# A change to a kernel

A Trainium2 kernel in raw Bass. Each change is traced through the code before it is run; then its result is given, and at the end why.

## The inputs

The reference program's inputs, by name, type and shape:

~~~text
x: float32 [3125, 256]
src: int32 [50000]
dst: int32 [50000]
edge_weight: float32 [50000]
L0_gnn_W_self: float32 [256, 256]
L0_gnn_W_neigh: float32 [256, 256]
L0_gnn_bias: float32 [256]
L0_ffn_ln_w: float32 [256]
L0_ffn_ln_b: float32 [256]
L0_ffn_W: float32 [256, 256]
L0_ffn_b: float32 [256]
~~~

## The kernel

This version passes the check below. Parts that the changes do not touch are left out, as marked.

~~~python
from contextlib import ExitStack
import concourse.bass as bass
from concourse import mybir
F32 = mybir.dt.float32
F16 = mybir.dt.float16
I32 = mybir.dt.int32
ALU = mybir.AluOpType
ACT = mybir.ActivationFunctionType
AX_X = mybir.AxisListType.X
def gnn_ffn_kernel(nc, x, src, dst, edge_weight, w_self, w_neigh, gnn_bias, ln_w, ln_b, w_ffn, b_ffn, out):
    N, C = x.shape
    E = src.shape[0]
    STEPS = 30
    LN_EPS = 1e-5
    EPS_WSUM = 1e-8
    EPS_NORM = 1e-12
    Y_SCALE = 100.0
    P = 112
    PJ = P // 4
    NT = -(-N // P)
    KC = C // 128
    GT = 4
    NG = NT // GT
    B = GT * P
    PA = 96
    PB = N // NT
    REST = N - PB * NT
    W = 64
    W_SHIFT = 6
    EG = 256
    RQ = 98
    GROUPS = 2 * RQ
    LAST = E - (GROUPS - 1) * EG
    SPAN = 3200
    SHIFT = 0.25
    RING = 28
    RG = RING // 2
    SEG = 4
    SEGS = RING // SEG
    BODIES = GROUPS // RG
    assert GT == 4 and NG == 7 and SPAN >= N + W and SPAN >= NT * P and NT == NG * GT and C == 256 and 0 < LAST <= EG
    assert GROUPS % RG == 0 and RING % SEG == 0 and 1 << W_SHIFT == W and PA < PB == P - 1 and NT == 2 * BODIES
    ln1_dram = nc.dram_tensor("ln1_scratch", [NT * P, C], F32, kind="Internal").ap()
    with ExitStack() as ctx:
        def sb(name, shape, dt=F32):
            return ctx.enter_context(nc.sbuf_tensor(name, shape, dt))
        def sem(name):
            return ctx.enter_context(nc.semaphore(name))
        x_sb = sb("x_sb", [P, NT, C])
        y_sb = sb("y_sb", [P, NT, C])
        work_all = sb("work", [128, NT, C])
        work = work_all[0:P, :, :]
        gath = sb("gath", [128, RING, C])
        row_slot = sb("row_slot", [P, 2, C])
        lnT = sb("lnT", [128, 2, KC, P])
        numT = sb("numT", [128, KC, SPAN])
        iota_f = sb("iota_f", [128, SPAN])
        gath_flat = gath[:, :, :].rearrange("p r c -> p (r c)")
        uT = gath_flat[:, 0:2 * KC * B].rearrange("p (r k n) -> p r k n", r=2, k=KC)
        sqT = gath_flat[:, 2 * KC * B:4 * KC * B].rearrange("p (r k n) -> p r k n", r=2, k=KC)
        loT = gath_flat[:, 4 * KC * B:RING * C].bitcast(F16)[:, 0:NG * KC * B].rearrange(
            "p (g k n) -> p g k n", g=NG, k=KC)
        hiT = iota_f[:, :].bitcast(F16)[:, 0:NG * KC * B].rearrange("p (g k n) -> p g k n", g=NG, k=KC)
        sT = numT[:, :, :].rearrange("p k n -> p (k n)")[:, 0:NG * KC * B].rearrange("p (g k n) -> p g k n", g=NG, k=KC)
        hnT = work_all[:, :, :].rearrange("p t c -> p (t c)")[:, 0:NG * KC * B].rearrange(
            "p (g k n) -> p g k n", g=NG, k=KC)
        small_i = sb("small_i", [128, 2, EG], I32)
# ... lines 68 to 78 left out
        idx = sb("idx", [128, RING], I32)
# ... lines 80 to 106 left out
        rstd = sb("rstd", [P, NT])
# ... lines 108 to 110 left out
        shift = sb("shift", [P, NT])
# ... lines 112 to 114 left out
        eps4 = sb("eps4", [128, GT])
        ZB = 4
        ps = ctx.enter_context(nc.psum_tensor("ps", [128, 8, 512], F32))
        psA = ps[:, 0:3, :]
        psB = ps[:, 3:8, :]
        psN = ps[:, 4:8, :]
        psZ = ps[:, 0:4, :]
        psF = ps[:, 4:6, :]
        psS = ps[:, 6, 0:128]
        s_dst = sem("dst_loaded")
        s_src = sem("src_loaded")
        s_wts = sem("edge_weights_loaded")
        s_x = [sem(f"x_loaded_{g}") for g in range(NG)]
        s_xe = sem("x_last_partitions_loaded")
        s_par = sem("parameters_loaded")
        s_ident = sem("ident_made")
        s_cst = sem("constants_made")
        s_touch = sem("touch_made")
        s_dve = sem("vector_chain")
# ... lines 134 to 138 left out
        s_ln1 = sem("ln1_made")
        s_ln1v = sem("ln1_last_group_made")
        s_ln1w = sem("ln1_in_dram")
# ... lines 142 to 145 left out
        s_row = sem("row_slot_filled")
        s_xT = sem("ln1_transposed")
        s_xTe = sem("ln1T_evicted")
        s_self = sem("self_product")
        s_selfe = sem("self_summed")
        s_idx = sem("indices_ready")
        s_g = [sem(f"gathered_{r}") for r in range(RING)]
        s_oh = sem("onehot_ready")
        s_go = sem("gathers_go")
        s_win = sem("window_product")
        s_num = sem("window_added")
        s_pad = sem("padding_made")
        s_xoh = sem("extra_onehot_ready")
        s_xwin = sem("extra_window_product")
        s_xnum = sem("extra_window_added")
        s_rw = sem("weight_sums_inverted")
        s_norm = sem("norms_ready")
        s_sum = sem("residual_and_stats")
        s_rstd1 = sem("first_rstd_ready")
# ... lines 165 to 196 left out
        K_LAST = STEPS * NG
        K_END = K_LAST + NG
        UNROLL = 2 * NG
        FOLDED = KC + 3 + 4 * KC
        LEAD = 2
        NA = 5
        BIAS_AT = (2, 3, 4, 5, K_LAST - 5, K_LAST - 3, K_LAST - 1)
        LASTG = (REST - 1) // GT
        def rows_of(g):
            return slice(g * GT, (g + 1) * GT)
        def row_blocks(dram):
            return dram[0:PB * NT, :].rearrange("(p t) c -> p t c", t=NT)
        def last_partition(dram):
            return dram[PB * NT:N, :].rearrange("(a t) c -> a t c", a=1)
        def ffn_slots(slot, eng, layer_step=None):
            if layer_step:
                for i in range(NG):
# ... lines 214 to 221 left out
            for q in range(K_LAST - NG + 1, K_END):
                slot(q, q)
        def lagged(q, d):
            return not isinstance(q, int) or 0 <= q - d < K_LAST
        def wait_block(eng, s, q, d):
            if not isinstance(q, int) or q - d >= 0:
                eng.wait_ge(s, q - d + 1 if isinstance(q, int) else q + (1 - d))
        def stats_of(r, row):
            return stats[:, r, :].rearrange("p (b y) -> p b y", y=32)[:, :, row]
        RUNS = [(0, BODIES, 2)]
        TRANSPOSE_AT, PRODUCT_AT, SUM_AT = (2, 9), (4, 11), (5, 12)
        def load_edges(eng, table, tile, s):
            full = table[0:RQ * EG].rearrange("(r k) -> r k", k=EG)
            eng.dma_start(tile[0:RQ, 0, :], full).then_inc(s, 16)
            rest = table[RQ * EG:(GROUPS - 1) * EG].rearrange("(r k) -> r k", k=EG)
            eng.dma_start(tile[0:PA, 1, :], rest[0:PA, :]).then_inc(s, 16)
            eng.dma_start(tile[PA:RQ - 1, 1, :], rest[PA:RQ - 1, :]).then_inc(s, 16)
            tail = table[(GROUPS - 1) * EG:E].rearrange("(a k) -> a k", a=1)
            eng.dma_start(tile[RQ - 1:RQ, 1, 0:LAST], tail).then_inc(s, 16)
        def fill_edges(eng, table, tile, s):
            fill = table[E - (EG - LAST):E].rearrange("(a k) -> a k", a=1)
            eng.dma_start(tile[RQ - 1:RQ, 1, LAST:EG], fill).then_inc(s, 16)
        @block.sync
        def _(sp):
            for g in range(NG):
                sp.dma_start(x_sb[0:PA, rows_of(g), :], row_blocks(x)[0:PA, rows_of(g), :]).then_inc(s_x[g], 16)
            load_edges(sp, dst, small_i, s_dst)
            fill_edges(sp, dst, small_i, s_dst)
            sp.wait_ge(s_dve, 1)
            load_edges(sp, edge_weight, rows_w, s_wts)
            for m, w in enumerate((w_self, w_neigh, w_ffn)):
                sp.dma_start(w_raw[:, m, :, :], w.rearrange("(k p) c -> p k c", p=128)).then_inc(s_par, 16)
            sp.dma_start(lnw_bc[:], ln_w.rearrange("(a c) -> a c", a=1).broadcast_to([128, C])).then_inc(s_par, 16)
            sp.dma_start(bias_bc[:], gnn_bias.rearrange("(a c) -> a c", a=1).broadcast_to([P, C])).then_inc(s_par, 16)
            sp.dma_start(bff_bc[:], b_ffn.rearrange("(a c) -> a c", a=1).broadcast_to([P, C])).then_inc(s_par, 16)
            sp.dma_start(lnb_col[:], ln_b.rearrange("(k p) -> p k", p=128), allow_slow_non_contiguous=True).then_inc(s_par, 16)
            sp.dma_start(bff_col[:], b_ffn.rearrange("(k p) -> p k", p=128), allow_slow_non_contiguous=True).then_inc(s_par, 16)
            ln1_out = ln1_dram.rearrange("(p t) c -> p t c", t=NT)
            for g in range(NG):
                if g < NA:
                    sp.wait_ge(s_ln1, (g + 1) * GT)
                else:
                    sp.wait_ge(s_ln1v, (g - NA + 1) * GT)
                sp.dma_start(ln1_out[:, rows_of(g), :], work[:, rows_of(g), :]).then_inc(s_ln1w, 16)
            for g in range(NG):
                sp.wait_ge(s_res, 2 * g + 2)
                sp.dma_start(row_blocks(out)[0:PA, rows_of(g), :], x_sb[0:PA, rows_of(g), :]).then_inc(s_out, 16)
                sp.dma_start(row_blocks(out)[PA:PB, rows_of(g), :], x_sb[PA:PB, rows_of(g), :]).then_inc(s_out, 16)
                if g == LASTG:
                    sp.dma_start(last_partition(out), x_sb[PB:P, 0:REST, :]).then_inc(s_out, 16)
            sp.wait_ge(s_out, 16 * (2 * NG + 1))
            sp.wait_ge(s_ln1w, 16 * NG)
        @block.gpsimd
        def _(pool):
            nc.gpsimd.memset(ident[:], 0.0).then_inc(s_pool, 1)
            pool.wait_ge(s_pool, 1)
            nc.gpsimd.affine_select(out=ident[:], in_=ident[:], compare_op=ALU.not_equal, fill=1.0, base=0,
                                    pattern=[[-1, 128]], channel_multiplier=1).then_inc(s_ident, 1)
            nc.gpsimd.memset(neighT[:, :, C:C + 1], 1.0 / (SHIFT * C)).then_inc(s_cst, 1)
            nc.gpsimd.iota(iota_f[:], pattern=[[1, SPAN]], base=0, channel_multiplier=0,
                           allow_small_or_imprecise_dtypes=True).then_inc(s_cst, 1)
            nc.gpsimd.memset(mhalf[:], -0.5).then_inc(s_cst, 1)
            nc.gpsimd.memset(eps4[:], LN_EPS).then_inc(s_eps, 1)
            pool.wait_ge(s_cst, 3)
            for g in range(NG):
                rows = rows_of(g)
                pool.wait_ge(s_var, g + 1)
                nc.gpsimd.tensor_tensor(rstd[:, rows], var[:, rows], mhalf[0:P, :], ALU.pow).then_inc(s_rec0, 1)
                pool.wait_ge(s_rec0, 2 * g + 1)
                nc.gpsimd.tensor_tensor(sd[:, rows], mv[:, rows, 0], rstd[:, rows], ALU.mult).then_inc(s_rec0, 1)
                pool.wait_ge(s_rec0, 2 * g + 2)
                nc.gpsimd.tensor_scalar(shift[:, rows], sd[:, rows], -1.0, SHIFT, ALU.mult, ALU.add).then_inc(s_rec, 1)
            pool.wait_ge(s_ln1w, 16 * NG)
            with pool.Fori(0, BODIES) as i:
                for seg in range(SEGS):
                    pool.wait_ge(s_idx, i * SEGS + (seg + 1))
                    pool.sem_inc(s_go, 1)
                    for r in range(seg * SEG, (seg + 1) * SEG):
                        nc.gpsimd.indirect_dma_start(
                            out=gath[:, r, :], out_offset=None, in_=ln1_dram[:, :],
                            in_offset=bass.IndirectOffsetOnAxis(ap=idx[:, r:r + 1], axis=0)).then_inc(s_g[r], 16)
            def layer_step(g):
                if g < NG:
                    pool.wait_ge(s_ss, (g + 1) * GT)
                    nc.gpsimd.tensor_scalar(ssq[:, rows_of(g)], ssq[:, rows_of(g)], EPS_NORM ** 2, None, ALU.max).then_inc(s_pool, 1)
                    pool.wait_ge(s_pool, g + 2)
                    nc.gpsimd.tensor_tensor(norm[:, rows_of(g)], ssq[:, rows_of(g)], mhalf[0:P, :], ALU.pow).then_inc(s_norm, 1)
                if 1 <= g <= NG:
                    n = g - 1
                    pool.wait_ge(s_var, NG + n + 1)
                    nc.gpsimd.tensor_tensor(rstd[:, rows_of(n)], var[:, rows_of(n)], mhalf[0:P, :], ALU.pow).then_inc(s_rstd1, 1)
            def bias_residual(g):
                pool.wait_ge(s_first, g + 1)
                nc.gpsimd.tensor_tensor(x_sb[:, rows_of(g), :], x_sb[:, rows_of(g), :],
                                        bff_bc[:, :].unsqueeze(1).broadcast_to([P, GT, C]), ALU.add).then_inc(s_xb, 1)
            def rstd_of(q, b, r):
                wait_block(pool, s_sumT, q, b)
                wait_block(pool, s_m2, q, b)
                nc.gpsimd.tensor_tensor(vstep[:, r, :], stats_of(r, 16), mean2[:, r, :], ALU.subtract).then_inc(s_v, 1)
                wait_block(pool, s_v, q, b)
                nc.gpsimd.tensor_tensor(vstep[:, r, :], vstep[:, r, :], eps4[:, :], ALU.add).then_inc(s_ve, 1)
                wait_block(pool, s_ve, q, b)
                wait_block(pool, s_fac, q, b + 2)
                nc.gpsimd.tensor_tensor(rstep[:, r, :], vstep[:, r, :], mhalf[:, :], ALU.pow).then_inc(s_rs, 1)
            def low_part(q, b, g):
                wait_block(pool, s_hn, q, b)
                wait_block(pool, s_hi, q, b)
                nc.gpsimd.tensor_tensor(loT[:, g, :, :], hnT[:, g, :, :], hiT[:, g, :, :], ALU.subtract).then_inc(s_lo, 1)
            def slot(q, i):
                if isinstance(q, int) and q in BIAS_AT:
                    bias_residual(BIAS_AT.index(q))
                if lagged(q, 2):
                    rstd_of(q, 2, (i - 2) % 2)
                if lagged(q, 4):
                    low_part(q, 4, (i - 4) % NG)
            pool.wait_ge(s_cst, 3)
            ffn_slots(slot, pool, layer_step)
        @block.scalar
        def _(act):
            act.dma_start(x_sb[PB:P, 0:REST, :], last_partition(x)).then_inc(s_xe, 16)
            for g in range(NG):
                if g == LASTG:
                    load_edges(act, src, src_i, s_src)
                    fill_edges(act, src, src_i, s_src)
                    act.wait_ge(s_touch, 2)
                act.dma_start(x_sb[PA:PB, rows_of(g), :], row_blocks(x)[PA:PB, rows_of(g), :]).then_inc(s_x[g], 16)
            for g in range(NA):
                act.wait_ge(s_rec, g + 1)
                for t in range(g * GT, (g + 1) * GT):
                    nc.scalar.activation(work[:, t, :], x_sb[:, t, :], ACT.Identity, bias=shift[:, t:t + 1],
                                         scale=rstd[:, t:t + 1]).then_inc(s_ln1, 1)
            act.wait_ge(s_pad, 1)
            nc.scalar.copy(numT[:, :, :].rearrange("p k n -> p (k n)"),
                           zero_col[:, 0:1].broadcast_to([128, KC * SPAN])).then_inc(s_num, 1)
            for m in range(4):
                act.wait_ge(s_wTt, m + 1)
                nc.scalar.copy(neighT[:, :, 0:C] if m == 1 else wT_all[:, m, :, :], psB[:, m % 2, 0:KC * C].rearrange("p (k c) -> p k c", k=KC)).then_inc(s_wTe, 1)
            act.wait_ge(s_touch, 1)
            nc.scalar.activation(touched[:], touch[:], ACT.Silu)
            for first, end, tiles in RUNS[0:2]:
                act.wait_ge(s_ln1v, (NG - NA) * GT)
                with act.Fori(first, end) as i:
                    for u in range(tiles):
                        nc.scalar.copy(row_slot[:, u, :], work[:, bass.ds(i * 2 + u, 1), :].rearrange("p a c -> p (a c)")).then_inc(s_row, 1)
                        act.wait_ge(s_xT, i * 2 + (u + 1))
                        nc.scalar.copy(lnT[:, u, :, :], psA[:, u, 0:KC * P].rearrange("p (k n) -> p k n", k=KC)).then_inc(s_xTe, 1)
            def squares(g):
                for t in range(g * GT, (g + 1) * GT):
                    act.wait_ge(s_gsum, t + 1)
                    nc.scalar.activation(work[:, t, :], y_sb[:, t, :], ACT.Square, accum_out=ssq[:, t:t + 1]).then_inc(s_ss, 1)
            def first_rows(g):
                act.wait_ge(s_shift, g + 1)
                for t in range(g * GT, (g + 1) * GT):
                    ins = nc.scalar.activation(y_sb[:, t, :], x_sb[:, t, :], ACT.Identity, bias=shift[:, t:t + 1],
                                               scale=rstd[:, t:t + 1])
                ins.then_inc(s_first, 1)
            def layer_step(g):
                if g < NG:
                    squares(g)
                if g >= LEAD:
                    first_rows(g - LEAD)
            def tanh_chunk(q, i, c):
                wait_block(act, s_z[c], q, 0)
                first = isinstance(q, int) and q < NG
                nc.scalar.activation(uT[:, i % 2, c, :], psZ[:, (i % 2) * KC + c, 0:B], ACT.Tanh,
                                     bias=zero_col[:, 0:1] if first else bcol[:, c:c + 1],
                                     scale=1.0 / Y_SCALE).then_inc(s_tanh[c], 1)
            def silu_chunk(q, i, c):
                wait_block(act, s_u, q, 1)
                if c == 0:
                    wait_block(act, s_hi, q, NG + 1)
                first = isinstance(q, int) and q - 1 < NG
                nc.scalar.activation(sT[:, (i - 1) % NG, c, :], uT[:, (i - 1) % 2, c, :], ACT.Silu,
                                     bias=zero_col[:, 0:1] if first else bcol[:, c:c + 1],
                                     scale=1.0 / Y_SCALE).then_inc(s_silu[c], 1)
            def square_rows(q, i):
                for c in range(KC):
                    wait_block(act, s_silu[c], q, 1)
                wait_block(act, s_sum2, q, 3)
                nc.scalar.activation(sqT[:, (i - 1) % 2, :, :], sT[:, (i - 1) % NG, :, :], ACT.Square).then_inc(s_sq, 1)
            def square_means(q, b, r):
                wait_block(act, s_sumT, q, b)
                wait_block(act, s_v, q, b + 2)
                nc.scalar.activation(mean2[:, r, :], stats_of(r, 0), ACT.Square).then_inc(s_m2, 1)
            def slot(q, i):
                if lagged(q, 0):
                    tanh_chunk(q, i, 0)
                    tanh_chunk(q, i, 1)
                if lagged(q, 1):
                    silu_chunk(q, i, 0)
                    silu_chunk(q, i, 1)
                if lagged(q, 2):
                    square_means(q, 2, (i - 2) % 2)
                if lagged(q, 1):
                    square_rows(q, i)
            ffn_slots(slot, act, layer_step)
        @block.vector
        def _(dve):
# ... lines 420 to 431 left out
            def group_tables():
# ... lines 433 to 437 left out
                dve.wait_ge(s_tabE, 3)
                nc.vector.tensor_tensor(tab_int[0:RQ, :], tab_max[0:RQ, :], tab_cols[0:RQ, 0:2], ALU.subtract).then_inc(s_tabE, 1)
                for q in range(2):
                    nc.vector.tensor_scalar(rows_d[0:RQ, q, :], rows_d[0:RQ, q, :], tab_cols[0:RQ, q:q + 1], None,
                                            ALU.subtract).then_inc(s_tabE, 1)
                dve.wait_ge(s_tabE, 6)
                nc.vector.tensor_scalar(small_i[0:RQ, 0, 0:2], tab_int[0:RQ, :], W_SHIFT, None,
                                        ALU.arith_shift_right).then_inc(s_tabE, 1)
                dve.wait_ge(s_tabE, 7)
                nc.vector.tensor_scalar(tab_cols[0:RQ, 2:4], small_i[0:RQ, 0, 0:2], 1.0, None, ALU.add).then_inc(s_tabE, 1)
            def x_stats(g):
                tiles = range(g * GT, (g + 1) * GT)
                dve.wait_ge(s_x[g], 32)
                if g == 0:
                    dve.wait_ge(s_xe, 16)
                for t in tiles:
                    nc.vector.bn_stats(st[:, t, :], x_sb[:, t, :]).then_inc(s_stat0, 1)
                dve.wait_ge(s_stat0, g * 2 * GT + GT)
                for t in tiles:
                    nc.vector.bn_aggr(mv[:, t, :], st[:, t, :]).then_inc(s_stat0, 1)
                dve.wait_ge(s_stat0, (g + 1) * 2 * GT)
                nc.vector.tensor_scalar(var[:, rows_of(g)], mv[:, rows_of(g), 1], LN_EPS, None, ALU.add).then_inc(s_var, 1)
            per = GROUPS * 2
            x_stats(0)
            for g in range(NG):
                if g + 1 < NG:
                    x_stats(g + 1)
                if g >= NA:
                    dve.wait_ge(s_rec, g + 1)
                    for t in range(g * GT, (g + 1) * GT):
                        nc.vector.tensor_scalar(work[:, t, :], x_sb[:, t, :], rstd[:, t:t + 1], shift[:, t:t + 1],
                                                ALU.mult, ALU.add).then_inc(s_ln1v, 1)
                if g == 3:
                    dve.wait_ge(s_src, 80)
                    nc.vector.tensor_copy(rows_s[0:RQ, :, :], src_i[0:RQ, :, :]).then_inc(s_idxE, 1)
                if g == 4:
                    dve.wait_ge(s_idxT, 1)
                    nc.vector.tensor_copy(srcT[:, 0:per].rearrange("p (g h) -> p h g", h=2),
                                          psA[:, 0, 0:per].rearrange("p (h g) -> p h g", h=2)).then_inc(s_idxE, 1)
                if g == 5:
                    dve.wait_ge(s_idxE, 3)
                    for a in range(0, RING, SEG):
                        nc.vector.tensor_copy(idx[:, a:a + SEG], srcT[:, a:a + SEG]).then_inc(s_idx, 1)
            group_tables()
            dve.wait_ge(s_tabT, 1)
            nc.vector.tensor_copy(dstT[:, 0:GROUPS, :].rearrange("p g h -> p h g"),
                                  psA[:, 1, 0:per].rearrange("p (h g) -> p h g", h=2)).then_inc(s_tabE, 1)
            dve.wait_ge(s_tabT, 2)
            nc.vector.tensor_copy(tab[:, :, :].rearrange("p g a -> p a g"), psB[0:1, 0, 0:2 * GROUPS].rearrange("p (a g) -> p a g", a=2)).then_inc(s_tabE, 1)
            dve.wait_ge(s_tabT, 3)
            nc.vector.tensor_copy(wT[:, 0:GROUPS, :].rearrange("p g h -> p h g"),
# ... lines 489 to 496 left out
            dve.wait_ge(s_fold, KC + 2)
            nc.vector.tensor_scalar(rowmean[:, :, :], rowsum[:, :, :], 1.0 / C, None, ALU.mult).then_inc(s_fold, 1)
            dve.wait_ge(s_fold, KC + 3)
            for m in range(2):
                for k in range(KC):
                    nc.vector.tensor_scalar(w_raw[:, m, k, :], w_raw[:, m, k, :], rowmean[:, m, k:k + 1], None,
                                            ALU.subtract).then_inc(s_fold, 1)
            for k in range(KC):
                nc.vector.tensor_scalar(w_fold[:, k, :], w_fold[:, k, :], rowmean[:, 2, k:k + 1], Y_SCALE,
                                        ALU.subtract, ALU.mult).then_inc(s_fold, 1)
            for k in range(KC):
                nc.vector.tensor_copy(lnb_mat[:, k, :], lnb_col[:, k:k + 1].broadcast_to([128, P])).then_inc(s_fold, 1)
            dve.wait_ge(s_wTe, 4)
            nc.vector.tensor_copy(w16[:, 0, :, :], wT_all[:, 3, :, :]).then_inc(s_w16, 1)
            dve.wait_ge(s_w16, 1)
            nc.vector.tensor_tensor(w16[:, 1, :, :], wT_all[:, 3, :, :], w16[:, 0, :, :], ALU.subtract).then_inc(s_w16, 1)
            dve.wait_ge(s_bff, 1)
            nc.vector.tensor_tensor(bff_bc[:, :], bff_bc[:, :], psB[0:P, 0, 0:C], ALU.add).then_inc(s_fold, 1)
            dve.wait_ge(s_bff, 2)
            nc.vector.tensor_tensor(bcol[:, :], bff_col[:, :], psB[:, 1, 0:KC], ALU.add).then_inc(s_fold, 1)
            dve.wait_ge(s_fold, FOLDED + 2)
            nc.vector.tensor_scalar(b100[:, :], bcol[:, :], Y_SCALE, None, ALU.mult).then_inc(s_fold, 1)
            dve.sem_inc(s_selfe, 2)
            extra = dve.alloc_register("vector_extra_windows")
# ... lines 521 to 523 left out
            def make_onehot(o, g, k, s):
                for h in range(2):
                    nc.vector.tensor_scalar(o[:, h, :], iota_f[:, 0:W] if k is None else iota_f[:, bass.ds(k * W, W)],
                                            dstT[:, bass.ds(g, 1), h], wT[:, bass.ds(g, 1), h],
                                            ALU.is_equal, ALU.mult).then_inc(s, 1)
            def add_window(at, slot, s):
                cols = numT[:, :, bass.ds(at, W)]
                nc.vector.tensor_tensor(cols, cols, psB[:, slot, 0:KC * W].rearrange("p (c w) -> p c w", w=W),
                                        ALU.add).then_inc(s, 1)
            def self_sum(t, u):
                dve.wait_ge(s_self, t + 1)
                nc.vector.tensor_tensor(y_sb[:, bass.ds(t, 1), :].rearrange("p a c -> p (a c)"), psB[0:P, 2 + u, 0:C],
                                        bias_bc[:, :], ALU.add).then_inc(s_selfe, 1)
            dve.wait_ge(s_pad, 6)
            dve.wait_ge(s_cst, 3)
            make_onehot(onehot[:, 0, :, :], 0, None, s_oh)
            for first, end, tiles in RUNS:
                with dve.Fori(first, end) as i:
                    dve.load(entry, tab[0:1, bass.ds(i * RG, RG), :].rearrange("a g b -> a (g b)"))
                    for j in range(RG):
                        g = i * RG + j
                        make_onehot(onehot[:, (j + 1) % 2, :, :], g + 1, None, s_oh)
                        dve.wait_ge(s_win, g + 1)
                        dve.wait_ge(s_num, g + 1)
                        dve.wait_ge(s_xnum, dve.snap(extra, min_val=0, max_val=GROUPS * SPAN // W) + 1)
                        add_window(dve.snap(entry[2 * j], min_val=0, max_val=N - 1), j % 2, s_num)
                        count = dve.snap(entry[2 * j + 1], min_val=1, max_val=SPAN // W)
                        with dve.If(count > 1):
                            dve.reg_add(column, entry[2 * j], W)
                            with dve.Fori(1, count) as k:
                                done = dve.snap(extra, min_val=0, max_val=GROUPS * SPAN // W)
                                make_onehot(onehot[:, j % 2, :, :], g, k, s_xoh)
                                dve.wait_ge(s_num, g + 2)
                                dve.wait_ge(s_xnum, done + 1)
                                dve.wait_ge(s_xwin, done + 1)
                                add_window(dve.snap(column, min_val=0, max_val=N - 1), j % 2, s_xnum)
                                dve.reg_add(column, column, W)
                                dve.reg_add(extra, extra, 1)
                        if j % 2:
                            a = (j // 2) * SEG
                            nc.vector.tensor_copy(idx[:, a:a + SEG],
                                                  srcT[:, bass.ds((i + 1) * RING + a, SEG)]).then_inc(s_idx, 1)
                        if j in SUM_AT[0:tiles]:
                            self_sum(i * 2 + SUM_AT.index(j), SUM_AT.index(j))
            def weight_sums(g):
                rows = rows_of(g)
                dve.wait_ge(s_np, (g + 1) * GT)
                nc.vector.tensor_scalar(wsum[:, rows], psN[0:P, :, C], EPS_WSUM, None, ALU.max).then_inc(s_rw, 1)
                dve.wait_ge(s_rw, 2 * g + 1)
                nc.vector.reciprocal(wsum[:, rows], wsum[:, rows]).then_inc(s_rw, 1)
                dve.wait_ge(s_rw, 2 * g + 2)
            def layer_sum(g):
                for t in range(g * GT, (g + 1) * GT):
                    nc.vector.scalar_tensor_tensor(out=y_sb[:, t, :], in0=psN[0:P, t % ZB, 0:C], scalar=wsum[:, t:t + 1],
                                                   in1=y_sb[:, t, :], op0=ALU.mult, op1=ALU.add).then_inc(s_gsum, 1)
            def residual(g):
                dve.wait_ge(s_norm, g + 1)
                for t in range(g * GT, (g + 1) * GT):
                    nc.vector.scalar_tensor_tensor(out=x_sb[:, t, :], in0=y_sb[:, t, :], scalar=norm[:, t:t + 1],
                                                   in1=x_sb[:, t, :], op0=ALU.mult, op1=ALU.add).then_inc(s_sum, 1)
                for t in range(g * GT, (g + 1) * GT):
                    dve.wait_ge(s_sum, 3 * g * GT + t % GT + 1)
                    nc.vector.bn_stats(st[:, t, :], x_sb[:, t, :]).then_inc(s_sum, 1)
                for t in range(g * GT, (g + 1) * GT):
                    dve.wait_ge(s_sum, (3 * g + 1) * GT + t % GT + 1)
# ... lines 589 to 592 left out
            def first_shift(g):
                dve.wait_ge(s_rstd1, g + 1)
                nc.vector.scalar_tensor_tensor(out=shift[:, rows_of(g)], in0=mv[:, rows_of(g), 0], scalar=-1.0,
                                               in1=rstd[:, rows_of(g)], op0=ALU.mult, op1=ALU.mult).then_inc(s_shift, 1)
            dve.wait_ge(s_selfe, NT + 2)
            def layer_step(g):
                if g < NG:
                    weight_sums(g)
                    layer_sum(g)
                if g >= LEAD:
                    first_shift(g - LEAD)
                if 1 <= g <= NG:
                    residual(g - 1)
            def sum_u(q, i):
                for c in range(KC):
                    wait_block(dve, s_tanh[c], q, 0)
                nc.vector.tensor_tensor(uT[:, i % 2, :, :], psZ[:, (i % 2) * KC:(i % 2 + 1) * KC, 0:B], uT[:, i % 2, :, :],
                                        ALU.add).then_inc(s_u, 1)
            def strips(rows):
                return rows.rearrange("p k (x y) -> p k x y", y=PJ)
            def factors(r):
                return psF[:, r, :].rearrange("p (x y) -> p x y", y=32)[:, :, 0:PJ].unsqueeze(1).broadcast_to(
                    [128, KC, 4 * GT, PJ])
            def sums_to_columns(q, b, r):
                wait_block(dve, s_sum2, q, b)
                wait_block(dve, s_m2, q, b + 2)
                wait_block(dve, s_v, q, b + 2)
                nc.vector.transpose(stats[:, r, :], psS).then_inc(s_sumT, 1)
            def normalize(q, b, r, g):
                wait_block(dve, s_fac, q, b)
                nc.vector.tensor_tensor(strips(hnT[:, g, :, :]), strips(sT[:, g, :, :]), factors(r), ALU.mult).then_inc(s_hn, 1)
            def high_part(q, b, r, g):
                nc.vector.tensor_tensor(strips(hiT[:, g, :, :]), strips(sT[:, g, :, :]), factors(r), ALU.mult).then_inc(s_hi, 1)
            def result(g, n):
                dve.wait_ge(s_zr, g * 2 + n + 1)
                dve.wait_ge(s_xb, g + 1)
                rows = x_sb[:, g * GT + 2 * n:g * GT + 2 * n + 2, :].rearrange("p t c -> p (t c)")
                nc.vector.scalar_tensor_tensor(out=rows, in0=psZ[0:P, ((g + K_LAST) % 2) * 2 + n, :], scalar=1.0 / Y_SCALE,
                                               in1=rows, op0=ALU.mult, op1=ALU.add).then_inc(s_res, 1)
# ... lines 632 to 646 left out
        def _(pe):
            def transpose(o, i, n):
                return nc.tensor.transpose(o, i, ident[0:n, 0:n])
            pe.wait_ge(s_ident, 1)
            def transpose_table(o, table):
                for h in range(2):
                    for q in range(2):
                        at = h * GROUPS + q * RQ
                        mm = transpose(o[:, at:at + RQ], table[0:RQ, q, h * 128:(h + 1) * 128], RQ)
                return mm
# ... lines 657 to 677 left out
            for k in range(KC):
                mm = nc.tensor.matmul(psB[0:P, 0, 0:C], lnb_mat[:, k, :], wT_all[:, 2, k, :], start=(k == 0), stop=(k == KC - 1))
            mm.then_inc(s_bff, 1)
            for d in range(KC):
                for k in range(KC):
                    mm = nc.tensor.matmul(psB[:, 1, d:d + 1], wT_all[:, 2, k, d * 128:(d + 1) * 128], lnb_col[:, k:k + 1],
                                          start=(k == 0), stop=(k == KC - 1))
            mm.then_inc(s_bff, 1)
            pe.wait_ge(s_fold, FOLDED + 2)
            pe.wait_ge(s_cst, 3)
# ... lines 688 to 690 left out
            def window(j, s):
                for c in range(KC):
                    for h in range(2):
                        rows = gath[:, 2 * j + h, c * 128:(c + 1) * 128]
                        mm = nc.tensor.matmul(psB[:, j % 2, c * W:(c + 1) * W], rows, onehot[:, j % 2, h, :],
                                              start=(h == 0), stop=(h == 1))
                mm.then_inc(s, 1)
            def self_transposes(t, u):
                pe.wait_ge(s_row, t + 1)
                for k in range(KC):
                    mm = transpose(psA[:, u, k * P:(k + 1) * P], row_slot[:, u, k * 128:(k + 1) * 128], P)
                mm.then_inc(s_xT, 1)
            def self_product(t, u):
                pe.wait_ge(s_xTe, t + 1)
                pe.wait_ge(s_selfe, t + 1)
                for k in range(KC):
                    mm = nc.tensor.matmul(psB[0:P, 2 + u, 0:C], lnT[:, u, k, :], wT_all[:, 0, k, :],
                                          start=(k == 0), stop=(k == KC - 1))
                mm.then_inc(s_self, 1)
            pe.wait_ge(s_num, 1)
            for first, end, tiles in RUNS:
                with pe.Fori(first, end) as i:
                    pe.load(entry, tab[0:1, bass.ds(i * RG, RG), :].rearrange("a g b -> a (g b)"))
                    for j in range(RG):
                        g = i * RG + j
                        for h in range(2):
                            pe.wait_ge(s_g[2 * j + h], i * 16 + 16)
                        pe.wait_ge(s_oh, g * 2 + 2)
                        window(j, s_win)
                        count = pe.snap(entry[2 * j + 1], min_val=1, max_val=SPAN // W)
                        with pe.If(count > 1):
                            with pe.Fori(1, count) as k:
                                pe.wait_ge(s_xoh, pe.snap(extra, min_val=0, max_val=GROUPS * SPAN // W) * 2 + 2)
                                window(j, s_xwin)
                                pe.reg_add(extra, extra, 1)
                        if j in TRANSPOSE_AT[0:tiles]:
                            self_transposes(i * 2 + TRANSPOSE_AT.index(j), TRANSPOSE_AT.index(j))
                        if j in PRODUCT_AT[0:tiles]:
                            self_product(i * 2 + PRODUCT_AT.index(j), PRODUCT_AT.index(j))
            pe.wait_ge(s_num, GROUPS + 1)
            pe.wait_ge(s_xnum, pe.snap(extra, min_val=0, max_val=GROUPS * SPAN // W) + 1)
            pe.wait_ge(s_selfe, NT + 2)
            num_tile = numT[:, :, 0:NT * P].rearrange("p k (n t) -> p k t n", t=NT)
            for t in range(NT):
                if t >= ZB:
                    pe.wait_ge(s_gsum, t - ZB + 1)
                for k in range(KC):
                    mm = nc.tensor.matmul(psN[0:P, t % ZB, 0:C + 1], num_tile[:, k, t, :], neighT[:, k, :],
                                          start=(k == 0), stop=(k == KC - 1))
                mm.then_inc(s_np, 1)
            pe.wait_ge(s_gsum, NT)
            TERMS = [(c, wp, part) for part, wp in ((0, 0), (0, 1), (1, 0)) for c in range(KC)]
            def first_chunk(q, i, d):
                if q >= 2:
                    pe.wait_ge(s_u, q - 1)
                if d == 0:
                    pe.wait_ge(s_first, q + 1)
                for j in range(GT):
                    mm = transpose(psZ[:, (i % 2) * KC + d, j * P:(j + 1) * P], y_sb[:, q * GT + j, d * 128:(d + 1) * 128], P)
                mm.then_inc(s_z[d], 1)
            def chunk(q, i, d):
                wait_block(pe, s_u, q, 2)
                g = i % NG
                if d == 0:
                    wait_block(pe, s_hi, q, NG)
                    wait_block(pe, s_lo, q, NG)
                for n, (c, wp, part) in enumerate(TERMS):
                    mm = nc.tensor.matmul(psZ[:, (i % 2) * KC + d, 0:B], w16[:, wp, c, d * 128:(d + 1) * 128],
                                          (loT if part else hiT)[:, g, c, :], start=(n == 0), stop=(n == len(TERMS) - 1))
                mm.then_inc(s_z[d], 1)
# ... lines 761 to 788 left out
            def spread_factors(q, b, r):
                wait_block(pe, s_rs, q, b)
                wait_block(pe, s_hi, q, b + 2)
                for n in range(GT):
                    mm = transpose(psF[:, r, n * 128:(n + 1) * 128], rstep[:, r, n:n + 1].broadcast_to([128, 128]), 128)
                mm.then_inc(s_fac, 1)
            def main(q, i, d):
                if isinstance(q, int) and q < NG:
                    first_chunk(q, i, d)
                elif isinstance(q, int) and q >= K_LAST:
                    last_rows(q, d)
                else:
                    chunk(q, i, d)
            def slot(q, i):
                main(q, i, 0)
                main(q, i, 1)
                if lagged(q, 2):
                    column_sums(q, 2, (i - 2) % 2, (i - 2) % NG)
                if lagged(q, 3):
                    spread_factors(q, 3, (i - 3) % 2)
            pe.wait_ge(s_w16, 2)
            ffn_slots(slot, pe)
_INS = ['x', 'src', 'dst', 'edge_weight', 'L0_gnn_W_self', 'L0_gnn_W_neigh', 'L0_gnn_bias', 'L0_ffn_ln_w',
        'L0_ffn_ln_b', 'L0_ffn_W', 'L0_ffn_b']
def kernel(**inputs):
# ... lines 814 to 819 left out
    for name in _INS:
        a = _np.ascontiguousarray(inputs[name])
        arrays[f"in_{name}_dram"] = a
        args.append(nc.dram_tensor(f"in_{name}_dram", a.shape, _mybir.dt.from_np(a.dtype), kind="ExternalInput").ap())
    out = nc.dram_tensor("out_0_dram", inputs['x'].shape, _mybir.dt.float32, kind="ExternalOutput").ap()
# ... lines 825 to 828 left out
~~~

## The check

Each version is built for the chip and then run in the instruction-level simulator with its race detector on. The run must end, and the outputs must be finite and agree with the reference within bounds. A version can fail by a data race, a semaphore race, a deadlock, NaN or inf, wrong values, a read of memory that it has not written, or a refusal by the build. The simulator fills memory that was never written with NaN and refuses most reads of bytes that still belong to an earlier tile. The race detector takes semaphore waits and drains, with what follows from them, as order. Queue order serves between TensorE's matmuls and transposes, except in the row-tile case below; on another engine it does not order a compute instruction's write after an earlier compute instruction's read, whatever the distance. It also counts as data races, when nothing orders them, two engines on one PSUM bank and 32-partition quadrant, reads included; two matmuls from different row tiles of one tiling mode into one bank and quadrant; and two Pool instructions in which different Q7 cores both read or both write the same 16 partitions, the cores being counted from each operand's start partition. A wait on an engine's compute instruction covers its earlier compute instructions. Most reads of SBUF or PSUM bytes last written under another tensor's name are refused, padding included.

## Change 1, to the kernel above

~~~diff
--- before.py
+++ after.py
@@ -55,6 +55,10 @@
         lnT = sb("lnT", [128, 2, KC, P])
         numT = sb("numT", [128, KC, SPAN])
         iota_f = sb("iota_f", [128, SPAN])
+        parts = work_all[:, :, :].rearrange("p t c -> p (t c)").bitcast(F16).rearrange("p (m t c) -> p m t c", m=2, t=NT)
+        hot = sb("hot", [P, 2, GT, 128], F16)
+        node_id = sb("node_id", [P, NT])
+        srcF = sb("srcF", [128, 2, BODIES])
         gath_flat = gath[:, :, :].rearrange("p r c -> p (r c)")
         uT = gath_flat[:, 0:2 * KC * B].rearrange("p (r k n) -> p r k n", r=2, k=KC)
         sqT = gath_flat[:, 2 * KC * B:4 * KC * B].rearrange("p (r k n) -> p r k n", r=2, k=KC)
@@ -121,6 +125,8 @@
         psZ = ps[:, 0:4, :]
         psF = ps[:, 4:6, :]
         psS = ps[:, 6, 0:128]
+        ps_src = ps[0:P, 2, 0:128]
+        psD = ps[:, 7, :].rearrange("p (a c) -> p a c", a=2)
         s_dst = sem("dst_loaded")
         s_src = sem("src_loaded")
         s_wts = sem("edge_weights_loaded")
@@ -152,6 +158,15 @@
         s_g = [sem(f"gathered_{r}") for r in range(RING)]
         s_oh = sem("onehot_ready")
         s_go = sem("gathers_go")
+        s_node = sem("node_numbers_made")
+        s_srcF = sem("dense_sources_kept")
+        s_high1 = sem("ln1_high_parts")
+        s_low1 = sem("ln1_low_parts")
+        s_sbc = sem("dense_sources_spread")
+        s_hot = sem("dense_onehot_ready")
+        s_dense = sem("dense_chunk_product")
+        s_dA = sem("dense_first_slot_filled")
+        s_dB = sem("dense_second_slot_filled")
         s_win = sem("window_product")
         s_num = sem("window_added")
         s_pad = sem("padding_made")
@@ -228,7 +243,9 @@
                 eng.wait_ge(s, q - d + 1 if isinstance(q, int) else q + (1 - d))
         def stats_of(r, row):
             return stats[:, r, :].rearrange("p (b y) -> p b y", y=32)[:, :, row]
-        RUNS = [(0, BODIES, 2)]
+        RUNS = [(0, BODIES - 1, 2), (BODIES - 1, BODIES, 2)]
+        DENSE = (4, 18)
+        HALF = RG // 2
         TRANSPOSE_AT, PRODUCT_AT, SUM_AT = (2, 9), (4, 11), (5, 12)
         def load_edges(eng, table, tile, s):
             full = table[0:RQ * EG].rearrange("(r k) -> r k", k=EG)
@@ -262,7 +279,7 @@
                     sp.wait_ge(s_ln1, (g + 1) * GT)
                 else:
                     sp.wait_ge(s_ln1v, (g - NA + 1) * GT)
-                sp.dma_start(ln1_out[:, rows_of(g), :], work[:, rows_of(g), :]).then_inc(s_ln1w, 16)
+                sp.dma_start(ln1_out[:, rows_of(g), :], y_sb[:, rows_of(g), :]).then_inc(s_ln1w, 16)
             for g in range(NG):
                 sp.wait_ge(s_res, 2 * g + 2)
                 sp.dma_start(row_blocks(out)[0:PA, rows_of(g), :], x_sb[0:PA, rows_of(g), :]).then_inc(s_out, 16)
@@ -281,6 +298,8 @@
             nc.gpsimd.iota(iota_f[:], pattern=[[1, SPAN]], base=0, channel_multiplier=0,
                            allow_small_or_imprecise_dtypes=True).then_inc(s_cst, 1)
             nc.gpsimd.memset(mhalf[:], -0.5).then_inc(s_cst, 1)
+            nc.gpsimd.iota(node_id[:], pattern=[[1, NT]], base=0, channel_multiplier=NT,
+                           allow_small_or_imprecise_dtypes=True).then_inc(s_node, 1)
             nc.gpsimd.memset(eps4[:], LN_EPS).then_inc(s_eps, 1)
             pool.wait_ge(s_cst, 3)
             for g in range(NG):
@@ -292,14 +311,19 @@
                 pool.wait_ge(s_rec0, 2 * g + 2)
                 nc.gpsimd.tensor_scalar(shift[:, rows], sd[:, rows], -1.0, SHIFT, ALU.mult, ALU.add).then_inc(s_rec, 1)
             pool.wait_ge(s_ln1w, 16 * NG)
+            def gather(r, signal):
+                nc.gpsimd.indirect_dma_start(
+                    out=gath[:, r, :], out_offset=None, in_=ln1_dram[:, :],
+                    in_offset=bass.IndirectOffsetOnAxis(ap=idx[:, r:r + 1], axis=0)).then_inc(signal, 16)
+            pool.wait_ge(s_idx, DENSE[0] // SEG + 1)
+            gather(DENSE[0], s_dA)
             with pool.Fori(0, BODIES) as i:
                 for seg in range(SEGS):
                     pool.wait_ge(s_idx, i * SEGS + (seg + 1))
                     pool.sem_inc(s_go, 1)
                     for r in range(seg * SEG, (seg + 1) * SEG):
-                        nc.gpsimd.indirect_dma_start(
-                            out=gath[:, r, :], out_offset=None, in_=ln1_dram[:, :],
-                            in_offset=bass.IndirectOffsetOnAxis(ap=idx[:, r:r + 1], axis=0)).then_inc(s_g[r], 16)
+                        if r not in DENSE:
+                            gather(r, s_g[r])
             def layer_step(g):
                 if g < NG:
                     pool.wait_ge(s_ss, (g + 1) * GT)
@@ -348,23 +372,36 @@
             for g in range(NA):
                 act.wait_ge(s_rec, g + 1)
                 for t in range(g * GT, (g + 1) * GT):
-                    nc.scalar.activation(work[:, t, :], x_sb[:, t, :], ACT.Identity, bias=shift[:, t:t + 1],
+                    nc.scalar.activation(y_sb[:, t, :], x_sb[:, t, :], ACT.Identity, bias=shift[:, t:t + 1],
                                          scale=rstd[:, t:t + 1]).then_inc(s_ln1, 1)
             act.wait_ge(s_pad, 1)
             nc.scalar.copy(numT[:, :, :].rearrange("p k n -> p (k n)"),
                            zero_col[:, 0:1].broadcast_to([128, KC * SPAN])).then_inc(s_num, 1)
+            for g in range(NG):
+                if g >= NA:
+                    act.wait_ge(s_ln1v, (g - NA + 1) * GT)
+                else:
+                    act.wait_ge(s_ln1, (g + 1) * GT)
+                nc.scalar.copy(parts[0:P, 0, rows_of(g), :], y_sb[:, rows_of(g), :]).then_inc(s_high1, 1)
             for m in range(4):
                 act.wait_ge(s_wTt, m + 1)
                 nc.scalar.copy(neighT[:, :, 0:C] if m == 1 else wT_all[:, m, :, :], psB[:, m % 2, 0:KC * C].rearrange("p (k c) -> p k c", k=KC)).then_inc(s_wTe, 1)
             act.wait_ge(s_touch, 1)
             nc.scalar.activation(touched[:], touch[:], ACT.Silu)
-            for first, end, tiles in RUNS[0:2]:
-                act.wait_ge(s_ln1v, (NG - NA) * GT)
+            def dense_rows(a, i, chunks, signal):
+                act.wait_ge(s_dense, i * RG + (chunks + 1))
+                nc.scalar.copy(gath[:, DENSE[a], :], psD[:, a, :]).then_inc(signal, 16)
+            act.wait_ge(s_ln1v, (NG - NA) * GT)
+            for first, end, tiles in RUNS:
                 with act.Fori(first, end) as i:
                     for u in range(tiles):
-                        nc.scalar.copy(row_slot[:, u, :], work[:, bass.ds(i * 2 + u, 1), :].rearrange("p a c -> p (a c)")).then_inc(s_row, 1)
+                        nc.scalar.copy(row_slot[:, u, :], y_sb[:, bass.ds(i * 2 + u, 1), :].rearrange("p a c -> p (a c)")).then_inc(s_row, 1)
                         act.wait_ge(s_xT, i * 2 + (u + 1))
                         nc.scalar.copy(lnT[:, u, :, :], psA[:, u, 0:KC * P].rearrange("p (k n) -> p k n", k=KC)).then_inc(s_xTe, 1)
+                        if u == 0:
+                            dense_rows(1, i, HALF, s_dB)
+                    if end < BODIES:
+                        dense_rows(0, i, RG, s_dA)
             def squares(g):
                 for t in range(g * GT, (g + 1) * GT):
                     act.wait_ge(s_gsum, t + 1)
@@ -465,7 +502,7 @@
                 if g >= NA:
                     dve.wait_ge(s_rec, g + 1)
                     for t in range(g * GT, (g + 1) * GT):
-                        nc.vector.tensor_scalar(work[:, t, :], x_sb[:, t, :], rstd[:, t:t + 1], shift[:, t:t + 1],
+                        nc.vector.tensor_scalar(y_sb[:, t, :], x_sb[:, t, :], rstd[:, t:t + 1], shift[:, t:t + 1],
                                                 ALU.mult, ALU.add).then_inc(s_ln1v, 1)
                 if g == 3:
                     dve.wait_ge(s_src, 80)
@@ -474,6 +511,8 @@
                     dve.wait_ge(s_idxT, 1)
                     nc.vector.tensor_copy(srcT[:, 0:per].rearrange("p (g h) -> p h g", h=2),
                                           psA[:, 0, 0:per].rearrange("p (h g) -> p h g", h=2)).then_inc(s_idxE, 1)
+                    for a in range(2):
+                        nc.vector.tensor_copy(srcF[:, a, :], psA[:, 0, 0:GROUPS].rearrange("p (i j) -> p j i", j=RG)[:, DENSE[a] // 2, :]).then_inc(s_srcF, 1)
                 if g == 5:
                     dve.wait_ge(s_idxE, 3)
                     for a in range(0, RING, SEG):
@@ -534,9 +573,20 @@
                 dve.wait_ge(s_self, t + 1)
                 nc.vector.tensor_tensor(y_sb[:, bass.ds(t, 1), :].rearrange("p a c -> p (a c)"), psB[0:P, 2 + u, 0:C],
                                         bias_bc[:, :], ALU.add).then_inc(s_selfe, 1)
+            def dense_onehot(n, c):
+                nc.vector.tensor_tensor(hot[:, c, :, :], ps_src.unsqueeze(1).broadcast_to([P, GT, 128]),
+                                        node_id[:, rows_of(n)].unsqueeze(2).broadcast_to([P, GT, 128]),
+                                        ALU.is_equal).then_inc(s_hot, 1)
+            for g in range(NG):
+                dve.wait_ge(s_high1, g + 1)
+                nc.vector.tensor_tensor(parts[0:P, 1, rows_of(g), :], y_sb[:, rows_of(g), :], parts[0:P, 0, rows_of(g), :],
+                                        ALU.subtract).then_inc(s_low1, 1)
             dve.wait_ge(s_pad, 6)
             dve.wait_ge(s_cst, 3)
             make_onehot(onehot[:, 0, :, :], 0, None, s_oh)
+            dve.wait_ge(s_node, 1)
+            dve.wait_ge(s_sbc, 1)
+            dense_onehot(0, 0)
             for first, end, tiles in RUNS:
                 with dve.Fori(first, end) as i:
                     dve.load(entry, tab[0:1, bass.ds(i * RG, RG), :].rearrange("a g b -> a (g b)"))
@@ -559,6 +609,11 @@
                                 add_window(dve.snap(column, min_val=0, max_val=N - 1), j % 2, s_xnum)
                                 dve.reg_add(column, column, W)
                                 dve.reg_add(extra, extra, 1)
+                        if end < BODIES or j + 1 < HALF:
+                            if (j + 1) % HALF == 0:
+                                dve.wait_ge(s_sbc, i * 2 + (j + 1) // HALF + 1)
+                            dve.wait_ge(s_dense, g + 1)
+                            dense_onehot((j + 1) % HALF, (j + 1) % 2)
                         if j % 2:
                             a = (j // 2) * SEG
                             nc.vector.tensor_copy(idx[:, a:a + SEG],
@@ -707,6 +762,19 @@
                     mm = nc.tensor.matmul(psB[0:P, 2 + u, 0:C], lnT[:, u, k, :], wT_all[:, 0, k, :],
                                           start=(k == 0), stop=(k == KC - 1))
                 mm.then_inc(s_self, 1)
+            def spread_sources(a, i):
+                column = srcF[:, a, i:i + 1] if isinstance(i, int) else srcF[:, a, bass.ds(i, 1)]
+                transpose(ps_src, column.broadcast_to([128, P]), 128).then_inc(s_sbc, 1)
+            def dense_chunk(a, j):
+                n = j % HALF
+                for t in range(GT):
+                    for m in range(2):
+                        mm = nc.tensor.matmul(psD[:, a, :], hot[:, j % 2, t, :], parts[0:P, m, n * GT + t, :],
+                                              start=(n == 0 and t == 0 and m == 0), stop=(n == HALF - 1 and t == GT - 1 and m == 1))
+                mm.then_inc(s_dense, 1)
+            pe.wait_ge(s_srcF, 2)
+            spread_sources(1, 0)
+            pe.sem_inc(s_dense, 1)
             pe.wait_ge(s_num, 1)
             for first, end, tiles in RUNS:
                 with pe.Fori(first, end) as i:
@@ -714,7 +782,10 @@
                     for j in range(RG):
                         g = i * RG + j
                         for h in range(2):
-                            pe.wait_ge(s_g[2 * j + h], i * 16 + 16)
+                            if 2 * j + h in DENSE:
+                                pe.wait_ge((s_dA, s_dB)[DENSE.index(2 * j + h)], i * 16 + 16)
+                            else:
+                                pe.wait_ge(s_g[2 * j + h], i * 16 + 16)
                         pe.wait_ge(s_oh, g * 2 + 2)
                         window(j, s_win)
                         count = pe.snap(entry[2 * j + 1], min_val=1, max_val=SPAN // W)
@@ -723,6 +794,15 @@
                                 pe.wait_ge(s_xoh, pe.snap(extra, min_val=0, max_val=GROUPS * SPAN // W) * 2 + 2)
                                 window(j, s_xwin)
                                 pe.reg_add(extra, extra, 1)
+                        if end < BODIES or j < HALF:
+                            pe.wait_ge(s_hot, g + 1)
+                            if end < BODIES and j % HALF == HALF - 1:
+                                spread_sources(1 if j >= HALF else 0, i + 1)
+                            if j < HALF:
+                                pe.wait_ge(s_low1, j + 1)
+                            if j % HALF == 0:
+                                pe.wait_ge(s_dB if j else s_dA, i * 16 + 16)
+                            dense_chunk(1 if j < HALF else 0, j)
                         if j in TRANSPOSE_AT[0:tiles]:
                             self_transposes(i * 2 + TRANSPOSE_AT.index(j), TRANSPOSE_AT.index(j))
                         if j in PRODUCT_AT[0:tiles]:
~~~

### Trace

1. Hunks in order.
   - `parts`: F16 view of `work`. New tensors `hot` [112,2,4,128] F16, `node_id` [112,28], `srcF` [128,2,14].
   - `ps_src` is bank 2; `psD` is bank 7, two halves of 256 columns.
   - Nine semaphores. `RUNS` becomes bodies 0..12 and 13; `DENSE=(4,18)`, `HALF=7`.
   - sync: ln1 leaves from `y_sb`. Pool: `iota` of `node_id`; slots 4 and 18 lose their gathers except one first gather into slot 4.
   - scalar: ln1 goes to `y_sb`; high parts; `dense_rows` copies `psD` into `gath`.
   - vector: ln1 for groups 5 and 6 to `y_sb`, `srcF`, low parts, `dense_onehot`.
   - tensor: `spread_sources`, `dense_chunk`, a seed on `s_dense`, and the changed slot waits.

2. Shapes. `work` has 28*256 = 7168 F32 per partition, 14336 F16, which is 2*28*256: `parts` fills it exactly. `hot` is 2048 B, and the other two are 112 B each, so growth is small. `parts` keeps the name `work`, as do the later `hnT` and `squares` writes.

3. Does the column arithmetic name the right edges? Slot 4 is j=2, h=0; slot 18 is j=9, h=0. `psA[:, 0, 0:GROUPS]` is the h=0 half, column g = i*14+j, and `[:, DENSE[a] // 2, :]` picks j=2 or 9 over 14 bodies. `node_id` is 28p+t, the layout of `"(p t) c -> p t c"`. The transpose of the [128,112] broadcast gives `ps_src[p,m] = src[m]`, so `hot` selects `y_sb` row p, t. The seven chunks cover t = 0..27. High plus low F16 keeps about 22 bits of these normalised values. Values match.

4. Could 0 times NaN enter from partition 111 beyond `REST`? `bn_stats(st[:, t, :], x_sb[:, t, :])` already reads all 112 partitions, and every ln1 row was already stored and multiplied. The filling lines are left out; the printed reads require finite bytes there, and the ln1 writers cover all 112 partitions of `y_sb`.

5. `y_sb` now holds ln1 and `self_sum` overwrites it. Is the DMA read finished? Pool waits `s_ln1w, 16 * NG` before any gather; the windows wait for gathers; DVE waits `s_win` before j=5. Closed. The row_slot read of tile t precedes `s_row`, transposes, `s_xTe`, product and `s_self`. The low-part read is on DVE itself, where queue order does not serve: PE waits `s_low1, j + 1` at j=0..4 before the chunks, and `self_sum` at j=5 waits on `s_self`, whose product at j=4 follows low part 5. Tiles 0 and 1 are group 0; group 6 is covered by j=6, and tiles 24..27 fall in bodies 12 and 13. The scalar high read is covered by `s_high1`.

6. `s_dense` by hand. The seed makes 1. At g=0 DVE waits 1 and writes `hot[1]`, unread so far. At g=1 it waits 2, chunk 0 done, and refills `hot[0]`. At g=100 it waits 101, chunk 99 done, same slot parity since 14 is even. In body 13, g=182 waits 183 = 1+182. DVE stops after j=5 there (`j + 1 < HALF`), and PE uses j=0..6, so chunk 188 needs `s_hot` 189 = 1+182+6. Exact.

7. `s_sbc`. The first spread makes 1. Body i: j=6 gives 2i+2, j=13 gives 2i+3; DVE waits `i * 2 + (j + 1) // HALF + 1`, the same numbers. Is bank 2 overwritten while DVE reads it? PE waits `s_hot, g + 1` first, and that one-hot is the last with the old sources; DVE waits `s_sbc` before the next. At the final spreads i+1 is 13, inside `srcF`. Which earlier instructions used bank 2 is partly left out, but PE passed `s_fold, FOLDED + 2` after DVE's table copies, so their reads are done.

8. Bank 7: two accumulation groups in one bank. The Trainium skill's PSUM page says `first_mm` clears the whole bank's bits, not data. Do the groups overlap? a=1 runs j=0..6, a=0 runs j=7..13, so one is complete before the other starts. Scalar's read of half 1 waits `i*14 + 8`, which is the seed, 14i chunks and seven more; PE waits `s_dB, i*16+16` at j=7. Half 0 is read at `i*14 + 15`, and PE waits `s_dA` at the next j=0. That same page makes PE against ACT on a bank and quadrant a collision; these waits keep them apart. In body 13 PE waits `s_dB` at j=9, so the later `psN[3]` write to bank 7 is ordered too.

9. `s_dA`: the gather gives 16, and each of bodies 0..12 gives 16 more; body 13 needs 13*16+16 = 224 = 14*16. Could two increments mix? Scalar's first increment follows chunk 13, which follows PE's wait for the full gather. No mixing. The increment of 16 on an ACT instruction stands against the overview page of the Trainium skill, "compute semaphores by 1". That bullet does not name a refusal for a larger step, so a residual build risk remains.

10. `gath` and `idx`. Slot 4 is rewritten after chunk 13, later than its window at j=2 and extras; slot 18 after chunk 6, later than j=9 of the previous body. Slot 4 of body 0 comes from the gather with `s_idx` at 2. `idx` 4..7 is refilled at j=3, after `s_win` of j=3, so after PE's `s_dA` wait. Slot 18 of body 0 is written by scalar before PE's `s_dB` wait passes. No unwritten read.

11. Deadlock? PE at j=7 needs scalar, which needs `s_xT` 2i+1 (j=2) and chunk 6: both earlier on PE. PE at j=9 needs `s_row`, after `dense_rows(1)`: fine. DVE at j=6 needs a spread that needs `s_hot` from j=5: fine. At the start, scalar's high copies wait for `s_ln1v`, which DVE sends in its loop, whose g=4 waits `s_idxT`. The PE order there is left out; self and neighbour weights are centred by DVE after that loop, so the printed order shows no cycle through `s_wTe`.

12. Operands. `dense_onehot` has one PSUM input and SBUF F16 output. `dense_chunk` is F16 by F16, K=112, 256 columns in one bank. Pool's `iota` touches only SBUF, starting at partition 0. `squares` overwrites `parts` only after `s_gsum`, which follows `s_np`, behind all chunks on PE. All legal.

13. No fault found. The riskiest access is scalar reading bank 7 between groups, closed by `pe.wait_ge(s_dB if j else s_dA, i * 16 + 16)`; the step of 16 on ACT and the unseen setup order leave doubt. The forecast is a pass.

Verdict before the run: it passes the check (chance of passing: 82 in 100).

### Result

The version was refused by the build.

~~~text
AssertionError: a register-held lhsT / LDWEIGHTS address is not supported with float32 operands
  line 701, in gnn_ffn_kernel: @block.tensor
  line 800, in _: spread_sources(1 if j >= HALF else 0, i + 1)
  line 767, in spread_sources: transpose(ps_src, column.broadcast_to([128, P]), 128).then_inc(s_sbc, 1)
  line 704, in transpose: return nc.tensor.transpose(o, i, ident[0:n, 0:n])
~~~

## Trying a fix

The message refuses a float32 stationary operand whose address is held in a register. It names line 800, `spread_sources(1 if j >= HALF else 0, i + 1)`, whose `i` is the loop variable of `pe.Fori`. The helper then takes `srcF[:, a, bass.ds(i, 1)]`, broadcasts it and passes it as the data of `transpose`, which loads it as lhsT. The change's helper set this off; its first call, `spread_sources(1, 0)`, has a fixed address. A repair must bring the next column to a fixed address, ordered against both engines. DVE suits: it already reads at register-held offsets, its `s_sbc` waits cover the previous transpose, and PE already waits for its one-hot. A copy before the one-hots of j=5 and j=12 serves PE at j=6 and j=13. The other new stationary operand, `hot`, has a fixed address.

~~~diff
--- before.py
+++ after.py
@@ -60,4 +60,5 @@
         node_id = sb("node_id", [P, NT])
         srcF = sb("srcF", [128, 2, BODIES])
+        src_col = sb("src_col", [128, 1])
         gath_flat = gath[:, :, :].rearrange("p r c -> p (r c)")
         uT = gath_flat[:, 0:2 * KC * B].rearrange("p (r k n) -> p r k n", r=2, k=KC)
@@ -614,4 +615,6 @@
                                 dve.wait_ge(s_sbc, i * 2 + (j + 1) // HALF + 1)
                             dve.wait_ge(s_dense, g + 1)
+                            if end < BODIES and (j + 2) % HALF == 0:
+                                nc.vector.tensor_copy(src_col[:, :], srcF[:, (j + 2) // HALF - 1, bass.ds(i + 1, 1)])
                             dense_onehot((j + 1) % HALF, (j + 1) % 2)
                         if j % 2:
@@ -763,6 +766,5 @@
                                           start=(k == 0), stop=(k == KC - 1))
                 mm.then_inc(s_self, 1)
-            def spread_sources(a, i):
-                column = srcF[:, a, i:i + 1] if isinstance(i, int) else srcF[:, a, bass.ds(i, 1)]
+            def spread_sources(column):
                 transpose(ps_src, column.broadcast_to([128, P]), 128).then_inc(s_sbc, 1)
             def dense_chunk(a, j):
@@ -774,5 +776,5 @@
                 mm.then_inc(s_dense, 1)
             pe.wait_ge(s_srcF, 2)
-            spread_sources(1, 0)
+            spread_sources(srcF[:, 1, 0:1])
             pe.sem_inc(s_dense, 1)
             pe.wait_ge(s_num, 1)
@@ -798,5 +800,5 @@
                             pe.wait_ge(s_hot, g + 1)
                             if end < BODIES and j % HALF == HALF - 1:
-                                spread_sources(1 if j >= HALF else 0, i + 1)
+                                spread_sources(src_col[:, 0:1])
                             if j < HALF:
                                 pe.wait_ge(s_low1, j + 1)
~~~

Every transpose now has a fixed data address. PE's `s_hot` wait covers the copy before the one-hot it counts, and DVE's earlier `s_sbc` wait covers the last read of `src_col`. No count changes. The copies pick `a` 0 at j=5 and 1 at j=12, body i+1 at most 13. The 4 bytes per partition should fit. The remaining risk is a second fault behind the refusal, in the left-out setup or the new bank 2 and 7 accesses. Chance of passing: 77 in 100.

The patched version stopped with an error in the simulator.

~~~text
RuntimeError: Attempt to update semaphore #171 dense_first_slot_filled but it's being used by a software dma
~~~

### A second try, on top of the first

The run shows that the address fault is gone: the build passed and the simulator ran until another fault appeared. It refuses an update of `dense_first_slot_filled`, which is `s_dA`, because a software DMA uses it. `gather(DENSE[0], s_dA)` on Pool raises it by 16 at completion; after chunk 13 ACT's `dense_rows(0, i, RG, s_dA)` raises the same semaphore through its copy. The counts agree, but a semaphore in use by a software DMA admits no update by an engine's compute instruction. The change mixed the two in Pool's first gather. A repair must give that gather its own semaphore and still seed `s_dA` with 16. `s_g[4]` was freed when slot 4 left the gather loop; PE can wait for it before the loop and add the 16. `s_dB` has only ACT's copies, so it needs no mending.

~~~diff
--- before.py
+++ after.py
@@ -318,5 +318,5 @@
                     in_offset=bass.IndirectOffsetOnAxis(ap=idx[:, r:r + 1], axis=0)).then_inc(signal, 16)
             pool.wait_ge(s_idx, DENSE[0] // SEG + 1)
-            gather(DENSE[0], s_dA)
+            gather(DENSE[0], s_g[DENSE[0]])
             with pool.Fori(0, BODIES) as i:
                 for seg in range(SEGS):
@@ -778,4 +778,6 @@
             spread_sources(srcF[:, 1, 0:1])
             pe.sem_inc(s_dense, 1)
+            pe.wait_ge(s_g[DENSE[0]], 16)
+            pe.sem_inc(s_dA, 16)
             pe.wait_ge(s_num, 1)
             for first, end, tiles in RUNS:
~~~

`s_dA` now takes 16 from PE and then 16 from ACT per body, so every printed wait keeps its count. ACT's first step still follows PE's body-0 waits through `s_dense`. PE waits for the full gather before reading slot 4, and Pool issues that gather without needing PE's loop, so no cycle appears. The remaining risk is a race or value fault that the early stop hid, in later bodies or in the left-out setup. Chance of passing: 80 in 100.

The patched version passed the check.

The check confirms both patches together; the final version was not run on a chip. The first run showed only that the build now accepts the fixed address, and the second that the semaphore split and the copies pass. Both faults are cured with the dense path intact. PE now waits for slot 4's first gather before the loop. No other printed line needs mending.

## Why change 1 failed

In `out = in.T @ identity` the data of a transpose is the stationary operand, and `srcF` takes the default type F32. The address rule comes from the build's message. Before the change the stationary operands printed in the loop, `gath`, `lnT` and `row_slot`, had fixed addresses, and that protected them.

The second rule is that a semaphore raised by a software DMA is not raised by an engine's instruction as well; the simulator's message refuses such an update, and the Trainium skill's DMA page says to dedicate a semaphore to DMA. Before the change each `s_g[r]` was raised in the printed lines only by its own gather, and ACT wrote no slot of `gath` in the edge loop. Matching counts and ordered increments do not meet this rule: it concerns who updates the semaphore.

On a chip. The build refuses this version, so no program exists and nothing reaches a chip.

The trace in hindsight. Step 3 worked out the values of the transpose, and step 7 wrote "At the final spreads i+1 is 13, inside `srcF`", which tests only the bound. Step 12 declared "All legal" without listing `spread_sources`; that is false, and so are the "No fault found" and the pass that step 13 forecast. The trace took a register offset to be as acceptable on the stationary side as on ACT or DVE.

The printed kernel gave a sign: ACT first copies a tile at a register offset into `row_slot[:, u, :]`, and `self_transposes` then reads only `row_slot[:, u, k * 128:(k + 1) * 128]`, a fixed address. The branch `isinstance(i, int)` marked the new exception.

Step 9 looked at the semaphore of the second fault and asked "Could two increments mix?". It answered from order and count, and did not ask whether a gather and an ACT copy may raise one semaphore at all. Its other doubt, the step of 16 on ACT, proved harmless for the check: the patched version keeps `then_inc(signal, 16)` and passes.

To carry over. When a change gives a TensorE matmul or transpose an operand sliced by a loop register, check which side is stationary and its dtype: this builder refuses a register-held float32 stationary address, so look for a copy to a fixed address first. When an engine takes over work from a software DMA, check also that the two do not raise the same semaphore.
